# A change to a kernel

A Trainium2 kernel in Tile for eight cores. Each change is traced through the code before it is run; then its result is given, and at the end why.

## The inputs

From the reference program:

~~~python
kernel_name = 'mk_early_fusion_d1_tok_img512_r4_4e34ba'
~~~

The reference program's inputs, by name, type and shape, before any split over the cores:

~~~text
x: bfloat16 [8, 518, 518, 3]
txt: bfloat16 [8, 77, 128]
L0_tok_conv_w: bfloat16 [16, 16, 15, 128]
L0_tok_conv_b: bfloat16 [128]
L0_tok_gamma: bfloat16 [128]
L0_tok_beta: bfloat16 [128]
L0_tok_dense_w: bfloat16 [128, 128]
L0_tok_dense_b: bfloat16 [128]
L0_attn_W_in: bfloat16 [128, 1536]
L0_attn_b_in: bfloat16 [1536]
L0_attn_W_out: bfloat16 [512, 128]
L0_attn_b_out: bfloat16 [128]
L0_ffn_pos_w: bfloat16 [128, 1, 3]
L0_ffn_pos_b: bfloat16 [128]
L0_ffn_qkv_w: bfloat16 [384, 128]
L0_ffn_qkv_b: bfloat16 [384]
L0_ffn_wo_w: bfloat16 [128, 128]
L0_ffn_wo_b: bfloat16 [128]
~~~

## The kernel

This version passes the check below.

~~~python
import concourse.tile as tile
from concourse import mybir
F32 = mybir.dt.float32
BF = mybir.dt.bfloat16
Op = mybir.AluOpType
AF = mybir.ActivationFunctionType
T = 1101
NT = 9
G = 9
BIG = 64.0
def input_shard_spec():
    return {
        "x": (("core_a", "core_b", "hbm"), None, None, None),
        "txt": (("core_a", "core_b", "hbm"), None, None),
    }
def kernel(tc, ins, outs):
    nc = tc.nc
    V, S, P, TE = nc.vector, nc.scalar, nc.gpsimd, nc.tensor
    out = outs[0]
    def nt(i):
        return 128 if i < 8 else T - 1024
    with tc.sbuf_pool(name="const", bufs=1) as cp:
        ident = cp.tile([128, 128], BF, name="ident")
        V.memset(ident[:], 1.0)
        P.affine_select(out=ident[:], in_=ident[:], compare_op=Op.is_equal, fill=0.0, base=0, pattern=[[-1, 128]], channel_multiplier=1)
        identB = cp.tile([128, 128], BF, name="identB")
        V.tensor_scalar(out=identB[:], in0=ident[:], scalar1=BIG, scalar2=None, op0=Op.mult)
        identC = cp.tile([128, 128], BF, name="identC")
        V.tensor_scalar(out=identC[:], in0=ident[:], scalar1=2 * BIG, scalar2=None, op0=Op.mult)
        tri = cp.tile([128, 128], BF, name="tri")
        V.memset(tri[:], 0.0)
        P.affine_select(out=tri[:], in_=tri[:], compare_op=Op.is_ge, fill=-30000.0, base=0, pattern=[[1, 128]], channel_multiplier=-1)
        ones_r = cp.tile([1, 128], BF, name="ones_r")
        V.memset(ones_r[:], 1.0)
        onesd = cp.tile([128, 1], BF, name="onesd")
        V.memset(onesd[:], 1.0 / 128)
        cent = cp.tile([128, 128], BF, name="cent")
        V.tensor_scalar(out=cent[:], in0=ident[:], scalar1=-1.0 / 128, scalar2=None, op0=Op.add)
        neghalf = cp.tile([128, 16], F32, name="neghalf")
        V.memset(neghalf[:], -0.5)
        biasA = cp.tile([128, 1], F32, name="biasA")
        V.memset(biasA[:], -BIG)
        biasC = cp.tile([128, 1], F32, name="biasC")
        V.memset(biasC[:], -2 * BIG)
        h2c = cp.tile([128, NT, 128], F32, name="h2c")
        x2T = cp.tile([128, 1112], BF, name="x2T")
        V.memset(x2T[:], 0.0)
        mine = cp.tile([128, NT, 128], BF, name="mine")
        V.memset(mine[:, 8, :], 0.0)
        win = cp.tile([128, 3, 8, 64], BF, name="win")
        for s in range(3):
            nc.scalar.dma_start(out=win[:, s], in_=ins["L0_attn_W_in"][:, :].rearrange("p (a s c) -> p s a c", s=3, c=64)[:, s])
        wout = cp.tile([128, 4, 128], BF, name="wout")
        nc.scalar.dma_start(out=wout[:], in_=ins["L0_attn_W_out"][:, :].rearrange("(j p) c -> p j c", p=128))
        bin4 = cp.tile([4, 3, 2, 64], BF, name="bin4")
        for s in range(3):
            nc.scalar.dma_start(out=bin4[:, s], in_=ins["L0_attn_b_in"][:].rearrange("(p a s d) -> p s a d", p=4, a=2, s=3)[:, s])
        bout = cp.tile([1, 128], BF, name="bout")
        nc.scalar.dma_start(out=bout[:], in_=ins["L0_attn_b_out"][:].unsqueeze(0))
        wd = cp.tile([128, 128], BF, name="wd")
        nc.scalar.dma_start(out=wd[:], in_=ins["L0_tok_dense_w"][:, :])
        rows = cp.tile([8, 128], BF, name="rows")
        vecs = ["L0_tok_conv_b", "L0_tok_gamma", "L0_tok_beta", "L0_ffn_pos_b"]
        for k, nme in enumerate(vecs):
            nc.scalar.dma_start(out=rows[k : k + 1, :], in_=ins[nme][:].unsqueeze(0))
        bd = cp.tile([1, 128], BF, name="bd")
        nc.scalar.dma_start(out=bd[:], in_=ins["L0_tok_dense_b"][:].unsqueeze(0))
        fqkv = cp.tile([128, 3, 128], BF, name="fqkv")
        nc.scalar.dma_start(out=fqkv[:], in_=ins["L0_ffn_qkv_w"][:, :].rearrange("(s o) c -> o s c", s=3))
        fb = cp.tile([1, 3, 128], BF, name="fb")
        nc.scalar.dma_start(out=fb[:].rearrange("p a b -> p (a b)"), in_=ins["L0_ffn_qkv_b"][:].unsqueeze(0))
        wo = cp.tile([128, 128], BF, name="wo")
        nc.scalar.dma_start(out=wo[:], in_=ins["L0_ffn_wo_w"][:, :])
        wob = cp.tile([1, 128], BF, name="wob")
        nc.scalar.dma_start(out=wob[:], in_=ins["L0_ffn_wo_b"][:].unsqueeze(0))
        pw = cp.tile([128, 3], BF, name="pw")
        nc.scalar.dma_start(out=pw[:], in_=ins["L0_ffn_pos_w"][:, :, :].rearrange("c a k -> c (a k)"))
        txt = cp.tile([77, 128], BF, name="txt")
        nc.scalar.dma_start(out=txt[:], in_=ins["txt"][0, :, :])
        colv = cp.tile([128, 4], F32, name="colv")
        colb = cp.tile([128, 4], BF, name="colb")
        c0b = cp.tile([128, 128], F32, name="c0b")
        c1b = cp.tile([128, 128], F32, name="c1b")
        c2b = cp.tile([128, 128], F32, name="c2b")
        Ac = cp.tile([128, 128], BF, name="Ac")
        qb = cp.tile([128, 3, 4], F32, name="qb")
        qbv = cp.tile([128, 4], BF, name="qbv")
        wp = cp.tile([128, 3, 2, 2, 4, 32], BF, name="wp")
        V.memset(wp[:], 0.0)
        wv = cp.tile([128, 3, 128], BF, name="wv")
        wT = cp.tile([128, 3, 128], BF, name="wT")
        woT = cp.tile([128, 128], BF, name="woT")
        qkb = cp.tile([128, 2, 2], F32, name="qkb")
        bvo = cp.tile([128, 1], BF, name="bvo")
        pwf = cp.tile([128, 3], F32, name="pwf")
        pwq = cp.tile([128, 3], F32, name="pwq")
        fbp = cp.tile([1, 2, 2, 4, 32], BF, name="fbp")
        V.memset(fbp[:], 0.0)
        wpu = cp.tile([128, 2, 2, 4, 32], BF, name="wpu")
        V.memset(wpu[:], 0.0)
        with tc.psum_pool(name="psA", bufs=2) as pa:
            def small(shape, dt=F32):
                return pa.tile(shape, dt, name="s", tag="s")
            p_ = small([128, 8], BF)
            TE.transpose(p_[:, 0:4], rows[0:4, :], ident[0:4, 0:4])
            V.tensor_copy(out=colv[:], in_=p_[:, 0:4])
            V.tensor_copy(out=colb[:], in_=p_[:, 0:4])
            A_ = cp.tile([128, 128], BF, name="A_")
            V.tensor_scalar(out=A_[:], in0=wd[:], scalar1=colv[:, 1:2], scalar2=None, op0=Op.mult)
            p_ = small([128, 128])
            TE.matmul(p_[:], lhsT=cent[:], rhs=A_[:], start=True, stop=True)
            V.tensor_copy(out=Ac[:], in_=p_[:])
            p_ = small([128, 128])
            TE.matmul(p_[:], lhsT=colb[:, 2:3].to_broadcast([128, 128]), rhs=wd[:], start=True, stop=False)
            TE.matmul(p_[:], lhsT=ones_r[:], rhs=bd[:], start=False, stop=True)
            V.tensor_copy(out=c0b[:], in_=p_[:])
            p_ = small([128, 3, 4], BF)
            for s in range(3):
                TE.transpose(p_[:, s, :], bin4[:, s].rearrange('p a d -> p (a d)'), ident[0:4, 0:4])
            V.tensor_copy(out=qb[:], in_=p_[:])
            V.tensor_copy(out=qbv[:], in_=p_[:, 2, :])
            p_ = small([128, 128])
            for j in range(4):
                TE.matmul(p_[:], lhsT=qbv[:, j : j + 1].to_broadcast([128, 128]), rhs=wout[:, j, :], start=(j == 0), stop=False)
            TE.matmul(p_[:], lhsT=ones_r[:], rhs=bout[:], start=False, stop=True)
            V.tensor_copy(out=c1b[:], in_=p_[:])
            p_ = small([128, 4, 128], BF)
            for s in range(3):
                TE.transpose(p_[:, s, :], fqkv[:, s, :], ident[:])
            TE.transpose(p_[:, 3, :], wo[:], ident[:])
            V.tensor_copy(out=wT[:], in_=p_[:, 0:3, :])
            V.tensor_copy(out=woT[:], in_=p_[:, 3, :])
            V.tensor_copy(out=pwf[:], in_=pw[:])
            V.tensor_scalar(out=pwf[:, 1:2], in0=pwf[:, 1:2], scalar1=1.0, scalar2=None, op0=Op.add)
            sc = 128.0 ** -0.5
            V.tensor_scalar(out=pwq[:], in0=pwf[:], scalar1=sc, scalar2=None, op0=Op.mult)
            for k in range(3):
                V.tensor_scalar(out=wv[:, k, :], in0=wT[:, 2, :], scalar1=pwf[:, k : k + 1], scalar2=None, op0=Op.mult)
                for qk in range(2):
                    V.tensor_scalar(
                        out=wp[:, k, qk].rearrange("p g h s -> p (g h) s")[:, :, 0:16],
                        in0=wT[:, qk, :].rearrange("p (h d) -> p h d", d=16),
                        scalar1=(pwq if qk == 0 else pwf)[:, k : k + 1], scalar2=None, op0=Op.mult)
            for qk in range(2):
                V.tensor_copy(out=wpu[:, qk].rearrange("p g h s -> p (g h) s")[:, :, 0:16], in_=wT[:, qk, :].rearrange("p (h d) -> p h d", d=16))
                V.tensor_copy(out=fbp[:, qk].rearrange("p g h s -> p (g h) s")[:, :, 0:16], in_=fb[:, qk, :].rearrange("p (h d) -> p h d", d=16))
            p_ = small([128, 5])
            for qk in range(2):
                for g in range(2):
                    o = p_[:, qk * 2 + g : qk * 2 + g + 1]
                    TE.matmul(o, lhsT=wpu[:, qk, g].rearrange("p h s -> p (h s)"), rhs=colb[:, 3:4], start=True, stop=False)
                    TE.matmul(o, lhsT=fbp[:, qk, g].rearrange("p h s -> p (h s)"), rhs=ones_r[:, 0:1], start=False, stop=True)
            TE.matmul(p_[:, 4:5], lhsT=wT[:, 2, :], rhs=colb[:, 3:4], start=True, stop=False)
            TE.matmul(p_[:, 4:5], lhsT=fb[:, 2, :], rhs=ones_r[:, 0:1], start=False, stop=True)
            V.tensor_scalar(out=qkb[:, 0, :], in0=p_[:, 0:2], scalar1=sc, scalar2=None, op0=Op.mult)
            V.tensor_copy(out=qkb[:, 1, :], in_=p_[:, 2:4])
            V.tensor_copy(out=bvo[:], in_=p_[:, 4:5])
            p_ = small([128, 128])
            TE.matmul(p_[:], lhsT=bvo[:].to_broadcast([128, 128]), rhs=woT[:], start=True, stop=False)
            TE.matmul(p_[:], lhsT=ones_r[:], rhs=wob[:], start=False, stop=True)
            V.tensor_copy(out=c2b[:], in_=p_[:])
            with tc.sbuf_pool(name="act1", bufs=1) as ap, tc.sbuf_pool(name="wk1", bufs=3) as wk:
                h = ap.tile([128, NT, 128], F32, name="h")
                r1 = ap.tile([128, NT, 128], F32, name="r1")
                with tc.sbuf_pool(name="conv", bufs=1) as vp, tc.sbuf_pool(name="convx", bufs=2) as xp:
                    ws = []
                    cw = ins["L0_tok_conv_w"]
                    for s in range(5):
                        w_ = vp.tile([54, 18, 128], BF, name=f"ws{s}")
                        (P if s % 2 else V).memset(w_[:], 0.0)
                        off, u0 = ((1, 1), (0, 1), (2, 1), (1, 0), (1, 2))[s]
                        for c in range(3):
                            (nc.sync, nc.gpsimd)[c % 2].dma_start(
                                out=w_[off * 3 + c : off * 3 + c + 46 : 3, u0 : u0 + 16, :],
                                in_=cw[:, :, s * 3 + c, :].rearrange("u v d -> v u d"))
                        ws.append(w_)
                    weff = vp.tile([54, 18, 128], BF, name="weff")
                    for lo, n in ((0, 12), (12, 6)):
                        pb = pa.tile([128, 12, 128], F32, name="big", tag="big")
                        for u in range(0, n, 4):
                            m = min(4, n - u)
                            for s in range(5):
                                TE.matmul(pb[0:54, u : u + m, :], lhsT=ident[0:54, 0:54], rhs=ws[s][:, lo + u : lo + u + m, :], start=(s == 0), stop=(s == 4))
                        S.copy(out=weff[:, lo : lo + n, :], in_=pb[0:54, 0:n, :])
                    XT = vp.tile([54, 32, 514], BF, name="XT")
                    V.memset(XT[:, :, 0:1], 0.0)
                    x = ins["x"]
                    for r in range(4):
                        xt = xp.tile([128, 1544], BF, name="xt")
                        V.memset(xt[:, 0:4], 0.0)
                        nc.sync.dma_start(out=xt[:, 3:1542], in_=x[0, r * 128 : (r + 1) * 128, 0:513, :].rearrange("h w c -> h (w c)"))
                        for g in range(4):
                            pt = small([54, 8, 128], BF)
                            for k in range(8):
                                b = 48 * (g * 8 + k)
                                TE.transpose(pt[:, k, :], xt[:, b : b + 54], ident[:])
                            (V.tensor_copy if g % 2 else S.copy)(out=XT[:, g * 8 : g * 8 + 8, 1 + r * 128 : 129 + r * 128], in_=pt[:])
                    xr = vp.tile([1, 1544], BF, name="xr")
                    V.memset(xr[:, 0:4], 0.0)
                    nc.sync.dma_start(out=xr[:, 3:1542], in_=x[0, 512:513, 0:513, :].rearrange("h w c -> h (w c)"))
                    pt = small([54, 32])
                    for k in range(32):
                        TE.matmul(pt[:, k : k + 1], lhsT=xr[:, 48 * k : 48 * k + 54], rhs=ones_r[:, 0:1], start=True, stop=True)
                    V.tensor_copy(out=XT[:, :, 513:514], in_=pt[:].unsqueeze(2))
                    yT = vp.tile([128, 1024], BF, name="yT")
                    sq = vp.tile([128, 1024], BF, name="sq")
                    for hf in range(2):
                        py = small([128, 512])
                        for u in range(18):
                            r0 = hf * 256 + u
                            rhs = XT[:, :, r0 : r0 + 241 : 16].rearrange("p w r -> p r w")
                            TE.matmul(py[:], lhsT=weff[:, u, :], rhs=rhs, start=(u == 0), stop=(u == 17))
                        S.activation(out=yT[:, hf * 512 : hf * 512 + 512], in_=py[:], func=AF.Identity, bias=colv[:, 0:1])
                        pc = small([128, 512])
                        TE.matmul(pc[:], lhsT=cent[:], rhs=yT[:, hf * 512 : hf * 512 + 512], start=True, stop=True)
                        S.activation(out=sq[:, hf * 512 : hf * 512 + 512], in_=pc[:], func=AF.Square)
                    pv = small([128, 8])
                    for i in range(8):
                        TE.matmul(pv[:, i : i + 1], lhsT=sq[:, i * 128 : i * 128 + 128], rhs=onesd[:], start=True, stop=True)
                    rs = vp.tile([128, 8], F32, name="rs")
                    V.tensor_scalar(out=rs[:], in0=pv[:], scalar1=1e-3, scalar2=None, op0=Op.add)
                    P.tensor_tensor(out=rs[:], in0=rs[:], in1=neghalf[:, 0:8], op=Op.pow)
                    for i in range(8):
                        ph = small([128, 128])
                        TE.matmul(ph[:], lhsT=yT[:, i * 128 : i * 128 + 128], rhs=Ac[:], start=True, stop=True)
                        V.scalar_tensor_tensor(out=h[:, i, :], in0=ph[:], scalar=rs[:, i : i + 1], in1=c0b[:], op0=Op.mult, op1=Op.add)
                    V.tensor_copy(out=h[0:77, 8, :], in_=txt[:])
                x1T = ap.tile([128, NT * 128], BF, name="x1T")
                V.memset(x1T[:, T:], 0.0)
                QT = ap.tile([128, 4, NT * 128], BF, name="QT")
                KT = ap.tile([128, 4, NT * 128], BF, name="KT")
                V1 = ap.tile([128, NT, 8, 65], BF, name="V1")
                V.memset(V1[:, :, :, 64:65], 1.0)
                def ln(src, n, dst):
                    st = wk.tile([128, 6], F32, name="st")
                    mv = wk.tile([128, 2], F32, name="mv")
                    rr = wk.tile([128, 1], F32, name="rr")
                    V.bn_stats(st[:n], src)
                    V.bn_aggr(mv[:n], st[:n])
                    V.tensor_scalar(out=rr[:n], in0=mv[:n, 1:2], scalar1=1e-5, scalar2=None, op0=Op.add)
                    P.tensor_tensor(out=rr[:n], in0=rr[:n], in1=neghalf[:n, 0:1], op=Op.pow)
                    V.tensor_scalar(out=dst, in0=src, scalar1=mv[:n, 0:1], scalar2=rr[:n, 0:1], op0=Op.subtract, op1=Op.mult)
                for i in range(NT):
                    n = nt(i)
                    x1 = wk.tile([128, 128], BF, name="x1")
                    ln(h[:n, i, :], n, x1[:n])
                    pt = small([128, 128], BF)
                    TE.transpose(pt[:, :n], x1[:n, :], ident[:n, :n])
                    V.tensor_copy(out=x1T[:, i * 128 : i * 128 + n], in_=pt[:, :n])
                    P.tensor_tensor(out=r1[:n, i, :], in0=h[:n, i, :], in1=x1[:n], op=Op.add)
                    P.tensor_tensor(out=r1[:n, i, :], in0=r1[:n, i, :], in1=c1b[:n], op=Op.add)
                for j in range(4):
                    for s, dst in ((0, QT), (1, KT)):
                        pb = pa.tile([128, 1536], F32, name="big", tag="big")
                        for c, n in ((0, 512), (512, 512), (1024, 128)):
                            TE.matmul(pb[:, c : c + n], lhsT=win[:, s, 2 * j : 2 * j + 2, :].rearrange('p a d -> p (a d)'), rhs=x1T[:, c : c + n], start=True, stop=True)
                        if s == 0:
                            S.activation(out=dst[:, j, :], in_=pb[:, 0:1152], func=AF.Identity, bias=qb[:, s, j : j + 1])
                        else:
                            V.tensor_scalar(out=dst[:, j, :], in0=pb[:, 0:1152], scalar1=qb[:, s, j : j + 1], scalar2=None, op0=Op.add)
                for i in range(NT):
                    n = nt(i)
                    pv = small([128, 8, 64])
                    TE.matmul(pv[:n], lhsT=x1T[:, i * 128 : i * 128 + n], rhs=win[:, 2], start=True, stop=True)
                    (V.tensor_copy if i % 2 else S.copy)(out=V1[:n, i, :, 0:64], in_=pv[:n])
                for i in range(NT):
                    n = nt(i)
                    hp = (8, 4, 4, 2, 2, 2, 1, 1, 1)[i]
                    on = wk.tile([128, 8, 64], BF, name="on")
                    for hg in range(2):
                        po = small([128, 4, 65])
                        m = min(hp, 4)
                        for h0 in range(0, 4, m):
                            pb = pa.tile([128, 12, 128], F32, name="big", tag="big")
                            for hh in range(m):
                                j, a = h0 + hh, hg
                                for kt in range(i + 1):
                                    o = pb[:, hh * (i + 1) + kt, 0:n]
                                    TE.matmul(o, lhsT=KT[64 * a : 64 * a + 64, j, kt * 128 : kt * 128 + 128], rhs=QT[64 * a : 64 * a + 64, j, i * 128 : i * 128 + n], start=True, stop=(kt < i))
                                    if kt == i:
                                        TE.matmul(o, lhsT=ident[:], rhs=tri[:, 0:n], start=False, stop=True)
                            nb = m * (i + 1)
                            pe = wk.tile([128, 12, 128], BF, name="pe")
                            S.activation(out=pe[:, 0:nb, 0:n], in_=pb[:, 0:nb, 0:n], func=AF.Exp, scale=0.125)
                            for hh in range(m):
                                hd = 2 * (h0 + hh) + hg
                                for kt in range(i + 1):
                                    kn = nt(kt)
                                    TE.matmul(po[:n, h0 + hh, :], lhsT=pe[:kn, hh * (i + 1) + kt, 0:n], rhs=V1[:kn, kt, hd, :], start=(kt == 0), stop=(kt == i))
                        rc = wk.tile([128, 4, 1], F32, name="rc")
                        V.reciprocal(out=rc[:n], in_=po[:n, :, 64:65])
                        V.tensor_tensor(out=on[:n].rearrange('p (j a) d -> p a j d', a=2)[:, hg], in0=po[:n, :, 0:64], in1=rc[:n].to_broadcast([n, 4, 64]), op=Op.mult)
                    pt = small([128, 4, 128], BF)
                    for j in range(4):
                        TE.transpose(pt[:, j, :n], on[:n, 2 * j : 2 * j + 2, :].rearrange('p a d -> p (a d)'), ident[:n, :n])
                    oT = wk.tile([128, 4, 128], BF, name="oT")
                    V.tensor_copy(out=oT[:, :, :n], in_=pt[:, :, :n])
                    pw_ = small([128, 128])
                    for j in range(4):
                        TE.matmul(pw_[:n], lhsT=oT[:, j, :n], rhs=wout[:, j, :], start=(j == 0), stop=(j == 3))
                    h2 = wk.tile([128, 128], F32, name="h2")
                    V.tensor_tensor(out=h2[:n], in0=pw_[:n], in1=r1[:n, i, :], op=Op.add)
                    P.tensor_tensor(out=h2c[:n, i, :], in0=h2[:n], in1=c2b[:n], op=Op.add)
                    x2 = wk.tile([128, 128], BF, name="x2")
                    ln(h2[:n], n, x2[:n])
                    pt = small([128, 128], BF)
                    TE.transpose(pt[:, :n], x2[:n, :], ident[:n, :n])
                    V.tensor_copy(out=x2T[:, 1 + i * 128 : 1 + i * 128 + n], in_=pt[:, :n])
            QT2 = cp.tile([128, 8, 1104], BF, name="QT2")
            P.memset(QT2[:], 0.0)
            KT2 = cp.tile([128, 2, G, 123], BF, name="KT2")
            V2 = cp.tile([128, G, 8, 17], BF, name="V2")
            V.memset(V2[:, :, :, 16:17], 1.0)
            for g in range(2):
                pb = pa.tile([128, 1536], F32, name="big", tag="big")
                for c, n in ((0, 512), (512, 512), (1024, 77)):
                    for k in range(3):
                        TE.matmul(pb[:, c : c + n], lhsT=wp[:, k, 0, g].rearrange("p h s -> p (h s)"), rhs=x2T[:, c + k : c + k + n], start=(k == 0), stop=(k == 2))
                for hh in range(4):
                    sl = slice(32 * hh, 32 * hh + 16)
                    if hh % 2:
                        S.activation(out=QT2[sl, g * 4 + hh, 0:T], in_=pb[sl, 0:T], func=AF.Identity, bias=qkb[sl, 0, g : g + 1])
                    else:
                        V.tensor_scalar(out=QT2[sl, g * 4 + hh, 0:T], in0=pb[sl, 0:T], scalar1=qkb[sl, 0, g : g + 1], scalar2=None, op0=Op.add)
                pb = pa.tile([128, 3, 512], F32, name="big", tag="big")
                for c in range(G):
                    for k in range(3):
                        TE.matmul(pb[:, c // 3, (c % 3) * 123 : (c % 3) * 123 + 123], lhsT=wp[:, k, 1, g].rearrange("p h s -> p (h s)"),
                                  rhs=x2T[:, c + k : c + k + 9 * 122 + 1 : 9], start=(k == 0), stop=(k == 2))
                V.tensor_scalar(out=KT2[:, g].rearrange("p (a b) e -> p a (b e)", a=3), in0=pb[:, :, 0:369], scalar1=qkb[:, 1, g : g + 1], scalar2=None, op0=Op.add)
            for c in range(G):
                pv = small([128, 8, 16])
                for k in range(3):
                    TE.matmul(pv[:123], lhsT=x2T[:, c + k : c + k + 9 * 122 + 1 : 9], rhs=wv[:, k, :], start=(k == 0), stop=(k == 2))
                (V.tensor_copy if c % 2 else S.copy)(out=V2[:123, c, :, 0:16], in_=pv[:123])
        with tc.psum_pool(name="psB", bufs=1) as pbp, tc.sbuf_pool(name="wk2", bufs=3) as wk, tc.manual_schedule(engines={mybir.EngineType.PE, mybir.EngineType.Activation, mybir.EngineType.DVE}):
            nk = [123 if c < 3 else 122 for c in range(G)]
            units = [(i, hd) for i in range(NT) for hd in range(8)]
            U = len(units)
            Ls, l9s, cds, tbs, nbs, Ms, tps, PTs, paccs, vas, tp9s, PT9s = ({} for _ in range(12))
            def qs_(u):
                i, hd = units[u]
                return QT2[:, hd, i * 128 : i * 128 + nt(i)]
            def fill(u, b):
                L = Ls[u, b] = pbp.tile([128, 492], F32, name=f"L{b}", tag=f"L{b}", bufs=2)
                i, hd = units[u]
                TE.matmul(L[: nt(i), :], lhsT=qs_(u), rhs=KT2[:, hd // 4, 4 * b : 4 * b + 4, :], start=True, stop=True)
            def fill9(u):
                i, hd = units[u]
                l9 = l9s[u // 4] = pbp.tile([128, 4, 128], F32, name="l9", tag="l9", bufs=1)
                for k in range(4):
                    TE.matmul(l9[: nt(i), k, 0:123], lhsT=qs_(u + k), rhs=KT2[:, hd // 4, 8, :], start=True, stop=True)
            def cmax(u, c):
                i, hd = units[u]
                n = nt(i)
                if u not in cds:
                    cds[u] = wk.tile([128, G, 8], F32, name="cd")
                if c < 8:
                    V.max(cds[u][:n, c, :], Ls[u, c // 4][:n, (c % 4) * 123 : (c % 4) * 123 + nk[c]])
                else:
                    V.max(cds[u][:n, 8, :], l9s[u // 4][:n, hd % 4, 0 : nk[8]])
            def merge(u, step):
                i, hd = units[u]
                n = nt(i)
                cf = cds[u][:n].rearrange("p a b -> p (a b)")
                if step == 0:
                    if hd == 0:
                        tbs[i] = wk.tile([128, 8, 8], F32, name="tb")
                        vas[i] = wk.tile([128, 8, 8], F32, name="va")
                    V.max(vas[i][:n, hd], cf)
                elif step == 1:
                    V.match_replace(cf, vas[i][:n, hd], cf, -3.0e38)
                elif step == 2:
                    V.max(tbs[i][:n, hd, :], cf)
                else:
                    nb = nbs[u] = wk.tile([128, 1], F32, name="nb")
                    V.scalar_tensor_tensor(out=nb[:n], in0=vas[i][:n, hd, 0:1], scalar=2.0 ** -20, in1=tbs[i][:n, hd, 7:8], op0=Op.mult, op1=Op.subtract)
            def mask9(u):
                i, hd = units[u]
                n = nt(i)
                M9 = Ms[u, 9] = wk.tile([128, 4, 123], BF, name="M9")
                V.tensor_tensor(out=M9[:n], in0=l9s[u // 4][:n, :, 0:123], in1=tbs[i][:n, hd - 3 : hd + 1, 7:8].to_broadcast([n, 4, 123]), op=Op.is_ge)
            def sign(u, b):
                n = nt(units[u][0])
                M = Ms[u, b] = wk.tile([128, 492], BF, name="M", bufs=6)
                S.activation(out=M[:n], in_=Ls[u, b][:n, :], func=AF.Sign, bias=nbs[u][:n, 0:1])
            def tfill(u, b):
                i, hd = units[u]
                n = nt(i)
                tp = tps[u, b] = pbp.tile([128, 4, 128], F32, name="tp", tag="tp", bufs=2)
                for cc in range(4):
                    if b < 2:
                        c = 4 * b + cc
                        TE.matmul(tp[:123, cc, 0:n], lhsT=Ms[u, b][:n, cc * 123 : cc * 123 + 123], rhs=identB[:n, :n], start=True, stop=False)
                        TE.matmul(tp[:123, cc, 0:n], lhsT=KT2[:, hd // 4, c, :], rhs=qs_(u), start=False, stop=True)
                    else:
                        TE.matmul(tp[:123, cc, 0:n], lhsT=Ms[u, 9][:n, cc, :], rhs=identC[:n, :n], start=True, stop=False)
                        TE.matmul(tp[:123, cc, 0:n], lhsT=KT2[:, hd // 4, 8, :], rhs=qs_(u - 3 + cc), start=False, stop=True)
            def texp(u, b):
                n = nt(units[u][0])
                PT = PTs[u, b] = wk.tile([128, 4, 128], BF, name="PT", bufs=10)
                S.activation(out=PT[:123, :, 0:n], in_=tps[u, b][:123, :, 0:n], func=AF.Exp, bias=(biasA if b < 2 else biasC)[:123])
            def pv_(u, b):
                i, hd = units[u]
                n = nt(i)
                if hd == 0 and b == 0:
                    paccs[i] = pbp.tile([128, 8, 17], F32, name="pacc", tag="pacc", bufs=1)
                    TE.matmul(paccs[i][:n].rearrange("p a b -> p (a b)"), lhsT=ident[:, :n], rhs=zer[:], start=True, stop=False)
                for cc in range(4):
                    c = 4 * b + cc if b < 2 else 8
                    h_ = hd if b < 2 else hd - 3 + cc
                    TE.matmul(paccs[i][:n, h_, :], lhsT=PTs[u, b][: nk[c], cc, 0:n], rhs=V2[: nk[c], c, h_, :],
                              start=False, stop=(hd == 7 and b == 2 and cc == 3))
            ons, pts = {}, {}
            zer = wk.tile([128, 136], BF, name='zer', bufs=1)
            V.memset(zer[:], 0.0)
            def keep(i):
                n = nt(i)
                TE.matmul(paccs[i][:n].rearrange("p a b -> p (a b)"), lhsT=ident[:, :n], rhs=zer[:], start=False, stop=False)
            def finish_(i, step):
                n = nt(i)
                if step == 0:
                    pacc = paccs[i]
                    rc = wk.tile([128, 8, 1], F32, name="rc")
                    V.reciprocal(out=rc[:n], in_=pacc[:n, :, 16:17])
                    on = ons[i] = wk.tile([128, 8, 16], BF, name="on")
                    V.tensor_tensor(out=on[:n], in0=pacc[:n, :, 0:16], in1=rc[:n].to_broadcast([n, 8, 16]), op=Op.mult)
                elif step == 1:
                    pt = pts[i] = pbp.tile([128, 128], BF, name="pt", tag="pacc", bufs=1)
                    TE.transpose(pt[:, :n], ons[i][:n].rearrange("p a b -> p (a b)"), ident[:n, :n])
                elif step == 4:
                    oT = ons[i] = wk.tile([128, 128], BF, name="oT")
                    S.copy(out=oT[:, :n], in_=pts[i][:, :n])
                elif step == 2:
                    pf = pts[i] = pbp.tile([128, 128], F32, name="pf", tag="pacc", bufs=1)
                    TE.matmul(pf[:n], lhsT=ons[i][:, :n], rhs=woT[:], start=True, stop=True)
                else:
                    V.tensor_tensor(out=mine[:n, i, :], in0=pts[i][:n], in1=h2c[:n, i, :], op=Op.add)
            jobs = []
            for u in range(U):
                jobs += [(u, 0), (u, 1)]
                if u % 4 == 3:
                    jobs.append((u, 2))
            for b in range(2):
                fill(0, b)
            fill9(0)
            for b in range(2):
                fill(1, b)
            for c in range(9):
                cmax(0, c)
            pend = []
            done_tile, fin = None, []
            pvq = []
            def flush():
                while pvq:
                    pv_(*pvq.pop(0))
            for u in range(U):
                nx = u + 1 < U
                last = u % 4 == 3
                merge(u, 0)
                if nx:
                    cmax(u + 1, 0 if last else 8)
                merge(u, 1)
                if nx:
                    cmax(u + 1, 1 if last else 0)
                merge(u, 2)
                if nx:
                    cmax(u + 1, 2 if last else 1)
                merge(u, 3)
                r, ti = u % 8, u // 8 - 1
                if r == 1 and u > 8:
                    finish_(ti, 0)
                if r == 2 and u > 8:
                    finish_(ti, 1)
                if r == 3 and u > 8:
                    finish_(ti, 3)
                if last:
                    mask9(u)
                    if nx:
                        fill9(u + 1)
                for b in range(2):
                    sign(u, b)
                    if u + 2 < U:
                        fill(u + 2, b)
                if nx:
                    for c in range(3 if last else 2, 8):
                        cmax(u + 1, c)
                if last and nx:
                    cmax(u + 1, 8)
                if r == 2 and u > 8:
                    finish_(ti, 4)
                for b in (0, 1, 2) if last else (0, 1):
                    if len(pend) == 2:
                        texp(*pend[0])
                        tfill(u, b)
                        pvq.append(pend.pop(0))
                        if r not in (1, 2) or u < 8:
                            flush()
                    else:
                        tfill(u, b)
                    pend.append((u, b))
                if r == 2 and u > 8:
                    finish_(ti, 2)
                if u > 1 and r not in (0, 1, 2):
                    for _ in range(0):
                        keep(units[u - 1][0])
            while pend:
                texp(*pend[0])
                pv_(*pend.pop(0))
            for st in (0, 1, 4, 2, 3):
                finish_(NT - 1, st)
        every = cp.tile([128, 8, NT * 128], BF, name="every")
        with tc.collective(replica_groups=[list(range(8))], shared_outs=[every[:]], sems=1) as cc:
            (recv,) = cc.sems
            cc.remote_dma_broadcast_einops(every[:], mine[:].rearrange("p a b -> p (a b)"), remote_sem=recv, repeat="R p f -> S p R f")
            cc.wait_inc(recv, 16, acquire=[every[:]])
        ev = every[:].rearrange("p b (t c) -> p b t c", c=128)
        for b in range(8):
            eng = (nc.sync, nc.scalar)[b % 2]
            eng.dma_start(out=out[b, 0:1024, :].rearrange("(t p) c -> p t c", p=128), in_=ev[:, b, 0:8, :])
            eng.dma_start(out=out[b, 1024:T, :], in_=ev[0:77, b, 8, :])
~~~

## The check

Each version is built for the chip and then run in the instruction-level simulator with its race detector on. The run must end, and the outputs must be finite and agree with the reference within bounds. A version can fail by a data race, a semaphore race, a deadlock, NaN or inf, wrong values, a read of memory that it has not written, or a refusal by the build. The simulator fills memory that was never written with NaN and refuses most reads of bytes that still belong to an earlier tile. Tile gives a tile its slot at its first write; tiles of one tag take their slots in the order in which the code first writes them, while other ready work may be reordered; a deadlock over slots is found when the kernel is built.

## Change 1, to the kernel above

~~~diff
--- before.py
+++ after.py
@@ -1,7 +1,9 @@
+import concourse.bass as bass
 import concourse.tile as tile
 from concourse import mybir
 F32 = mybir.dt.float32
 BF = mybir.dt.bfloat16
+I32 = mybir.dt.int32
 Op = mybir.AluOpType
 AF = mybir.ActivationFunctionType
 T = 1101
@@ -29,9 +31,25 @@
         V.tensor_scalar(out=identC[:], in0=ident[:], scalar1=2 * BIG, scalar2=None, op0=Op.mult)
         tri = cp.tile([128, 128], BF, name="tri")
         V.memset(tri[:], 0.0)
-        P.affine_select(out=tri[:], in_=tri[:], compare_op=Op.is_ge, fill=-30000.0, base=0, pattern=[[1, 128]], channel_multiplier=-1)
+        P.affine_select(out=tri[:], in_=tri[:], compare_op=Op.is_ge, fill=-8.0e9, base=0, pattern=[[1, 128]], channel_multiplier=-1)
         ones_r = cp.tile([1, 128], BF, name="ones_r")
         V.memset(ones_r[:], 1.0)
+        onesb = cp.tile([128, 1], BF, name="onesb")
+        V.memset(onesb[:], 1.0)
+        onA = cp.tile([128, NT, 8, 16], BF, name="onA")
+        P.memset(onA[:, 8], 0.0)
+        vaA = cp.tile([128, NT, 8, 8], F32, name="vaA")
+        P.memset(vaA[:, 8], 1.0)
+        tbA = cp.tile([128, NT, 8, 8], F32, name="tbA")
+        P.memset(tbA[:, 8], 0.0)
+        sgA = cp.tile([128, NT, 8, 2], F32, name="sgA")
+        P.memset(sgA[:, 8], -476.0)
+        c9A = cp.tile([128, NT, 8], F32, name="c9A")
+        P.memset(c9A[:, 8], 0.0)
+        c9t = cp.tile([128, 4, 64], F32, name='c9t')
+        P.memset(c9t[:], 0.0)
+        uid = cp.tile([1, 72], F32, name="uid")
+        P.iota(uid[:], pattern=[[1, 72]], base=1, channel_multiplier=0, allow_small_or_imprecise_dtypes=True)
         onesd = cp.tile([128, 1], BF, name="onesd")
         V.memset(onesd[:], 1.0 / 128)
         cent = cp.tile([128, 128], BF, name="cent")
@@ -43,6 +61,7 @@
         biasC = cp.tile([128, 1], F32, name="biasC")
         V.memset(biasC[:], -2 * BIG)
         h2c = cp.tile([128, NT, 128], F32, name="h2c")
+        P.memset(h2c[:, 8, :], 0.0)
         x2T = cp.tile([128, 1112], BF, name="x2T")
         V.memset(x2T[:], 0.0)
         mine = cp.tile([128, NT, 128], BF, name="mine")
@@ -306,7 +325,7 @@
                     pt = small([128, 128], BF)
                     TE.transpose(pt[:, :n], x2[:n, :], ident[:n, :n])
                     V.tensor_copy(out=x2T[:, 1 + i * 128 : 1 + i * 128 + n], in_=pt[:, :n])
-            QT2 = cp.tile([128, 8, 1104], BF, name="QT2")
+            QT2 = cp.tile([128, 8, 1152], BF, name="QT2")
             P.memset(QT2[:], 0.0)
             KT2 = cp.tile([128, 2, G, 123], BF, name="KT2")
             V2 = cp.tile([128, G, 8, 17], BF, name="V2")
@@ -328,12 +347,13 @@
                         TE.matmul(pb[:, c // 3, (c % 3) * 123 : (c % 3) * 123 + 123], lhsT=wp[:, k, 1, g].rearrange("p h s -> p (h s)"),
                                   rhs=x2T[:, c + k : c + k + 9 * 122 + 1 : 9], start=(k == 0), stop=(k == 2))
                 V.tensor_scalar(out=KT2[:, g].rearrange("p (a b) e -> p a (b e)", a=3), in0=pb[:, :, 0:369], scalar1=qkb[:, 1, g : g + 1], scalar2=None, op0=Op.add)
+            P.memset(KT2[:, :, 3:9, 122:123], 0.0)
             for c in range(G):
                 pv = small([128, 8, 16])
                 for k in range(3):
                     TE.matmul(pv[:123], lhsT=x2T[:, c + k : c + k + 9 * 122 + 1 : 9], rhs=wv[:, k, :], start=(k == 0), stop=(k == 2))
                 (V.tensor_copy if c % 2 else S.copy)(out=V2[:123, c, :, 0:16], in_=pv[:123])
-        with tc.psum_pool(name="psB", bufs=1) as pbp, tc.sbuf_pool(name="wk2", bufs=3) as wk, tc.manual_schedule(engines={mybir.EngineType.PE, mybir.EngineType.Activation, mybir.EngineType.DVE}):
+        with tc.psum_pool(name="psB", bufs=1) as pbp, tc.sbuf_pool(name="wk2", bufs=3) as wk, tc.sbuf_pool(name="fk", bufs=1) as fk, tc.manual_schedule(engines={mybir.EngineType.PE, mybir.EngineType.Activation, mybir.EngineType.DVE}):
             nk = [123 if c < 3 else 122 for c in range(G)]
             units = [(i, hd) for i in range(NT) for hd in range(8)]
             U = len(units)
@@ -365,8 +385,8 @@
                 cf = cds[u][:n].rearrange("p a b -> p (a b)")
                 if step == 0:
                     if hd == 0:
-                        tbs[i] = wk.tile([128, 8, 8], F32, name="tb")
-                        vas[i] = wk.tile([128, 8, 8], F32, name="va")
+                        tbs[i] = tbA[:, i]
+                        vas[i] = vaA[:, i]
                     V.max(vas[i][:n, hd], cf)
                 elif step == 1:
                     V.match_replace(cf, vas[i][:n, hd], cf, -3.0e38)
@@ -374,16 +394,20 @@
                     V.max(tbs[i][:n, hd, :], cf)
                 else:
                     nb = nbs[u] = wk.tile([128, 1], F32, name="nb")
-                    V.scalar_tensor_tensor(out=nb[:n], in0=vas[i][:n, hd, 0:1], scalar=2.0 ** -20, in1=tbs[i][:n, hd, 7:8], op0=Op.mult, op1=Op.subtract)
+                    V.scalar_tensor_tensor(out=nb[:n], in0=vas[i][:n, hd, 0:1], scalar=2.0 ** -23, in1=tbs[i][:n, hd, 7:8], op0=Op.mult, op1=Op.subtract)
             def mask9(u):
                 i, hd = units[u]
                 n = nt(i)
                 M9 = Ms[u, 9] = wk.tile([128, 4, 123], BF, name="M9")
                 V.tensor_tensor(out=M9[:n], in0=l9s[u // 4][:n, :, 0:123], in1=tbs[i][:n, hd - 3 : hd + 1, 7:8].to_broadcast([n, 4, 123]), op=Op.is_ge)
+                P.tensor_tensor(out=c9t[:n, :, 0:61], in0=M9[:n, :, 0:61], in1=M9[:n, :, 61:122], op=Op.add)
+                for k in (32, 16, 8, 4, 2):
+                    P.tensor_tensor(out=c9t[:n, :, 0:k], in0=c9t[:n, :, 0:k], in1=c9t[:n, :, k : 2 * k], op=Op.add)
+                P.tensor_tensor(out=c9A[:n, i, hd - 3 : hd + 1].unsqueeze(2), in0=c9t[:n, :, 0:1], in1=c9t[:n, :, 1:2], op=Op.add)
             def sign(u, b):
                 n = nt(units[u][0])
                 M = Ms[u, b] = wk.tile([128, 492], BF, name="M", bufs=6)
-                S.activation(out=M[:n], in_=Ls[u, b][:n, :], func=AF.Sign, bias=nbs[u][:n, 0:1])
+                S.activation(out=M[:n], in_=Ls[u, b][:n, :], func=AF.Sign, bias=nbs[u][:n, 0:1], accum_out=sgA[:n, units[u][0], units[u][1], b : b + 1])
             def tfill(u, b):
                 i, hd = units[u]
                 n = nt(i)
@@ -412,6 +436,79 @@
                     TE.matmul(paccs[i][:n, h_, :], lhsT=PTs[u, b][: nk[c], cc, 0:n], rhs=V2[: nk[c], c, h_, :],
                               start=False, stop=(hd == 7 and b == 2 and cc == 3))
             ons, pts = {}, {}
+            RE = (mybir.EngineType.PE, mybir.EngineType.Activation, mybir.EngineType.DVE)
+            def redo(i, hd):
+                n = 128
+                if isinstance(i, int) and i == 8:
+                    pass
+                one = slice if isinstance(i, int) else None
+                if one:
+                    qs = QT2[:, hd, i * 128 : i * 128 + 128]
+                    kt = lambda c0, m: KT2[:, hd // 4, c0 : c0 + m, :]
+                    vt = lambda c: V2[: nk[c], c, hd, :]
+                    od, oa, hc, mo = onA[:, i, hd, :], onA[:, i].rearrange("p a b -> p (a b)"), h2c[:, i, :], mine[:, i, :]
+                else:
+                    i_, hd_, g_, u_ = i
+                    qs = QT2[:].rearrange("p a b -> p (a b)")[:, bass.ds(hd, 128)]
+                    kt = lambda c0, m: KT2[:].rearrange("p g a b -> p g (a b)")[:, bass.ds(g_, 1), c0 * 123 : (c0 + m) * 123].rearrange("p g b -> p (g b)")
+                    vt = lambda c: V2[: nk[c], c, bass.ds(hd_, 1), :].rearrange("p a b -> p (a b)")
+                    od = onA[:].rearrange("p t a b -> p (t a) b")[:, bass.ds(u_, 1), :].rearrange("p a b -> p (a b)")
+                    oa = onA[:].rearrange("p t a b -> p t (a b)")[:, bass.ds(i_, 1), :].rearrange("p a b -> p (a b)")
+                    hc = h2c[:, bass.ds(i_, 1), :].rearrange("p a b -> p (a b)")
+                    mo = mine[:, bass.ds(i_, 1), :].rearrange("p a b -> p (a b)")
+                Lf = fk.tile([128, G * 123], F32, name="Lf")
+                for c0, m in ((0, 4), (4, 4), (8, 1)):
+                    pl = pbp.tile([128, 492], F32, name="pl", tag="tp", bufs=2)
+                    TE.matmul(pl[:, 0 : m * 123], lhsT=qs, rhs=kt(c0, m), start=True, stop=True)
+                    V.tensor_copy(out=Lf[:, c0 * 123 : (c0 + m) * 123], in_=pl[:, 0 : m * 123])
+                V.memset(Lf[:].rearrange("p (a b) -> p a b", b=123)[:, 3:9, 122:123], -3.0e38)
+                m8 = fk.tile([128, 2, 8], F32, name="m8")
+                V.max(m8[:, 0, :], Lf[:])
+                Lw = fk.tile([128, G * 123], F32, name="Lw")
+                V.match_replace(Lw[:], m8[:, 0, :], Lf[:], -3.0e38)
+                V.max(m8[:, 1, :], Lw[:])
+                nm = fk.tile([128, 1], F32, name="nm")
+                V.tensor_scalar(out=nm[:], in0=m8[:, 0, 0:1], scalar1=-1.0, scalar2=None, op0=Op.mult)
+                Ef = fk.tile([128, G * 123], F32, name="Ef")
+                S.activation(out=Ef[:], in_=Lf[:], func=AF.Exp, bias=nm[:, 0:1])
+                Pf = fk.tile([128, G, 123], BF, name="Pf")
+                V.scalar_tensor_tensor(out=Pf[:].rearrange("p a b -> p (a b)"), in0=Lf[:], scalar=m8[:, 1, 7:8], in1=Ef[:], op0=Op.is_ge, op1=Op.mult)
+                PTf = fk.tile([128, G, 128], BF, name="PTf")
+                for c0, m in ((0, 8), (8, 1)):
+                    pl = pbp.tile([128, 8, 128], BF, name="plt", tag="L0", bufs=2)
+                    for c in range(m):
+                        TE.transpose(pl[:123, c, :], Pf[:, c0 + c, :], ident[:])
+                    V.tensor_copy(out=PTf[:123, c0 : c0 + m, :], in_=pl[:123, 0:m, :])
+                po = pbp.tile([128, 17], F32, name="pof", tag="pacc", bufs=1)
+                for c in range(G):
+                    TE.matmul(po[:], lhsT=PTf[: nk[c], c, :], rhs=vt(c), start=(c == 0), stop=(c == G - 1))
+                rf = fk.tile([128, 1], F32, name="rf")
+                V.reciprocal(out=rf[:], in_=po[:, 16:17])
+                V.tensor_scalar(out=od, in0=po[:, 0:16], scalar1=rf[:, 0:1], scalar2=None, op0=Op.mult)
+                of = fk.tile([128, 128], BF, name="of")
+                V.tensor_copy(out=of[:], in_=oa)
+                pt = pbp.tile([128, 128], BF, name="ptf", tag="L1", bufs=2)
+                TE.transpose(pt[:], of[:], ident[:])
+                oT = fk.tile([128, 128], BF, name="oTf")
+                V.tensor_copy(out=oT[:], in_=pt[:])
+                pf = pbp.tile([128, 128], F32, name="pff", tag="L1", bufs=2)
+                TE.matmul(pf[:], lhsT=oT[:], rhs=woT[:], start=True, stop=True)
+                V.tensor_tensor(out=mo, in0=pf[:], in1=hc, op=Op.add)
+            def redo_listed(k):
+                ld = lambda r, mx: nc.values_load(vi[0:1, r, k : k + 1], engines=RE, min_val=0, max_val=mx)
+                with tc.If(cnt > k):
+                    redo((ld(0, 8), ld(1, 7), ld(2, 1), ld(3, 71)), ld(4, 7 * 1152 + 1024))
+                    if k < 3:
+                        redo_listed(k + 1)
+                    else:
+                        with tc.If(cnt > 4):
+                            for i in range(NT):
+                                hit = nc.values_load(fi[0:1, 72 + i : 73 + i], engines=RE)
+                                with tc.If(hit > 0):
+                                    for hd in range(8):
+                                        one = nc.values_load(fi[0:1, i * 8 + hd : i * 8 + hd + 1], engines=RE)
+                                        with tc.If(one > 0):
+                                            redo(i, hd)
             zer = wk.tile([128, 136], BF, name='zer', bufs=1)
             V.memset(zer[:], 0.0)
             def keep(i):
@@ -423,7 +520,7 @@
                     pacc = paccs[i]
                     rc = wk.tile([128, 8, 1], F32, name="rc")
                     V.reciprocal(out=rc[:n], in_=pacc[:n, :, 16:17])
-                    on = ons[i] = wk.tile([128, 8, 16], BF, name="on")
+                    on = ons[i] = onA[:, i]
                     V.tensor_tensor(out=on[:n], in0=pacc[:n, :, 0:16], in1=rc[:n].to_broadcast([n, 8, 16]), op=Op.mult)
                 elif step == 1:
                     pt = pts[i] = pbp.tile([128, 128], BF, name="pt", tag="pacc", bufs=1)
@@ -468,8 +565,6 @@
                     cmax(u + 1, 2 if last else 1)
                 merge(u, 3)
                 r, ti = u % 8, u // 8 - 1
-                if r == 1 and u > 8:
-                    finish_(ti, 0)
                 if r == 2 and u > 8:
                     finish_(ti, 1)
                 if r == 3 and u > 8:
@@ -487,6 +582,8 @@
                         cmax(u + 1, c)
                 if last and nx:
                     cmax(u + 1, 8)
+                if r == 1 and u > 8:
+                    finish_(ti, 0)
                 if r == 2 and u > 8:
                     finish_(ti, 4)
                 for b in (0, 1, 2) if last else (0, 1):
@@ -501,14 +598,43 @@
                     pend.append((u, b))
                 if r == 2 and u > 8:
                     finish_(ti, 2)
-                if u > 1 and r not in (0, 1, 2):
-                    for _ in range(0):
-                        keep(units[u - 1][0])
             while pend:
                 texp(*pend[0])
                 pv_(*pend.pop(0))
             for st in (0, 1, 4, 2, 3):
                 finish_(NT - 1, st)
+            rf = wk.tile([128, 3, NT, 8], F32, name="rf")
+            V.scalar_tensor_tensor(out=rf[:, 0], in0=vaA[:, :, :, 0], scalar=-1.0, in1=tbA[:, :, :, 7], op0=Op.mult, op1=Op.is_ge)
+            V.tensor_tensor(out=rf[:, 2], in0=sgA[:, :, :, 0], in1=sgA[:, :, :, 1], op=Op.add)
+            V.scalar_tensor_tensor(out=rf[:, 1], in0=vaA[:, :, :, 0], scalar=15.0, in1=rf[:, 0], op0=Op.is_gt, op1=Op.max)
+            V.scalar_tensor_tensor(out=rf[:, 0], in0=c9A[:], scalar=2.0, in1=rf[:, 2], op0=Op.mult, op1=Op.add)
+            rfb = wk.tile([128, NT * 8], BF, name="rfb")
+            V.scalar_tensor_tensor(out=rfb[:].rearrange("p (a b) -> p a b", b=8), in0=rf[:, 0], scalar=-952.0, in1=rf[:, 1], op0=Op.not_equal, op1=Op.max)
+            tot = pbp.tile([1, 72], F32, name="tot", tag="l9", bufs=1)
+            TE.matmul(tot[:], lhsT=onesb[:], rhs=rfb[:], start=True, stop=True)
+            ff = wk.tile([1, 96], F32, name="ff")
+            V.tensor_scalar(out=ff[:, 0:72], in0=tot[:], scalar1=0.5, scalar2=None, op0=Op.is_gt)
+            V.tensor_reduce(out=ff[:, 81:82], in_=ff[:, 0:72], axis=mybir.AxisListType.X, op=Op.add)
+            fi = wk.tile([1, 82], I32, name="fi")
+            V.tensor_copy(out=fi[:, 81:82], in_=ff[:, 81:82])
+            fl = wk.tile([1, 72], F32, name="fl")
+            V.tensor_tensor(out=fl[:], in0=ff[:, 0:72], in1=uid[:], op=Op.mult)
+            V.max(ff[:, 82:90], fl[:])
+            cnt = nc.values_load(fi[0:1, 81:82], engines=RE)
+            with tc.If(cnt > 0):
+                V.tensor_reduce(out=ff[:, 72:81], in_=ff[:, 0:72].rearrange("p (a b) -> p a b", b=8), axis=mybir.AxisListType.X, op=Op.max)
+                V.tensor_copy(out=fi[:, 0:81], in_=ff[:, 0:81])
+                vi = wk.tile([1, 5, 8], I32, name="vi")
+                V.tensor_scalar(out=ff[:, 82:90], in0=ff[:, 82:90], scalar1=1.0, scalar2=1.0, op0=Op.max, op1=Op.subtract)
+                V.tensor_copy(out=vi[:, 3, :], in_=ff[:, 82:90])
+                V.tensor_scalar(out=vi[:, 1, :], in0=vi[:, 3, :], scalar1=7, scalar2=None, op0=Op.bitwise_and)
+                V.tensor_scalar(out=vi[:, 0, :], in0=vi[:, 3, :], scalar1=3, scalar2=None, op0=Op.logical_shift_right)
+                V.tensor_scalar(out=vi[:, 2, :], in0=vi[:, 1, :], scalar1=2, scalar2=None, op0=Op.logical_shift_right)
+                qo = wk.tile([1, 2, 8], F32, name="qo")
+                V.tensor_scalar(out=qo[:, 0, :], in0=vi[:, 1, :], scalar1=1152.0, scalar2=None, op0=Op.mult)
+                V.tensor_scalar(out=qo[:, 1, :], in0=vi[:, 0, :], scalar1=128.0, scalar2=None, op0=Op.mult)
+                V.tensor_tensor(out=vi[:, 4, :], in0=qo[:, 0, :], in1=qo[:, 1, :], op=Op.add)
+                redo_listed(0)
         every = cp.tile([128, 8, NT * 128], BF, name="every")
         with tc.collective(replica_groups=[list(range(8))], shared_outs=[every[:]], sems=1) as cc:
             (recv,) = cc.sems
~~~

### Trace

**1. Hunks in order.**
- Imports `bass`; adds `I32`.
- `tri` fill goes from -30000 to -8.0e9.
- New const tiles: `onesb`, `onA`, `vaA`, `tbA`, `sgA`, `c9A`, `c9t`, `uid`. Plane 8 of `onA`, `vaA`, `tbA`, `sgA` and `c9A` and all of `c9t` are memset on GpSimd.
- `h2c[:, 8, :]` is zeroed.
- `QT2` widens from 1104 to 1152 columns.
- `KT2[:, :, 3:9, 122:123]` is zeroed after its writes.
- New SBUF pool `fk`, bufs=1.
- `merge` writes into `tbA`/`vaA`; epsilon 2^-20 becomes 2^-23.
- `mask9` gains a GpSimd count tree into `c9A`.
- `sign` gains `accum_out` into `sgA`.
- New `redo` and `redo_listed`, using PSUM tags tp, L0, L1, pacc.
- `finish_` step 0 writes `onA[:, i]` and moves later in the loop body; an empty `range(0)` loop goes.
- New tail: flags, `tot` on tag l9, `values_load`, nested `tc.If`.

**2. Mask fill.** Does -8.0e9 make inf or NaN? The matmul with `ident` adds finite products; 0 times -8e9 is 0. Exp gets about -1e9 after `scale=0.125` and yields 0. The diagonal stays unmasked because `is_ge` keeps equality, so the denominator is positive. Harmless.

**3. Are the planes written before they are read?** Tiles 0 to 7 have n = 128. `V.max(vas[i][:n, hd], cf)` runs for every unit, so `vaA` is full there, and `tbA` likewise through step 2. `sgA` gets b = 0 and 1 for all 72 units. `mask9` runs at u%4==3 and writes heads hd-3..hd, so each tile gets heads 0–3 and 4–7. Tile 8 has n = 77; partitions 77..127 hold the memsets. `onA` follows the same pattern through `finish_` step 0. Nothing is left as NaN.

**4. The count tree.** `c9t[:n, :, 0:61]` takes 0:61 plus 61:122, that is 122 columns = nk[8]. Columns 61..63 stay at the memset zero: k=32 writes 0:32 and reads 32:64, k=16 writes 0:16, and so on to k=2. The last line adds columns 0 and 1. The next call rewrites 0:61 in full. Each partition stays with one Q7 core, so the cross-core warning in the Trainium skill's GPSIMD page does not apply. All operands are SBUF. The M9 slot (3 buffers) now also waits for GpSimd, but these GpSimd operations wait only on DVE's mask and earlier GpSimd work; no cycle.

**5. Does the flag constant agree?** Two Sign sums cover 984 columns. With s of 16 selected there and 16-s in chunk 8, the total is 2s-984+2(16-s) = -952, the tested value. Chunks 3..7 each include a padded column 122. The new KT2 memset makes its logit 0, so it gives Sign(nb) = -1 for a positive threshold. Without a positive threshold the pads count as +1 and the unit is flagged. Pad rows give -476-476+0 = -952, with va=1, tb=0: -1≥0 false, 1>15 false. Not flagged.

**6. Can 2^-23 vanish?** For a positive threshold t in [2^e, 2^(e+1)), va ≥ t, so va·2^-23 ≥ 2^(e-23), one fp32 ulp of t. `nb` therefore lands at least one ulp below t in magnitude, and the 16th value signs +1. A close 17th, or a chunk with more than eight winners, changes the count and is flagged. The sums are small integers, exact in fp32, and `sgA` is F32.

**7. Moved step 0.** At u=8 the pending jobs (7,1) and (7,2) are exponentiated and flushed, since r=0; pacc of tile 0 is closed. At u=9, r=1, `finish_(0,0)` now follows the `cmax(10, …)` calls, whose fills were issued at u=8. The flush is withheld at r=1 and 2, so the next pacc writer is `pt` at u=10 step 1, later in code. PE does not need pacc's slot within u=9. For u=17 and u=65 the pattern repeats. DVE waits on nothing that needs this read first; the order holds.

**8. PSUM.** L0×2, L1×2, l9, tp×2, pacc = 8 banks. `plt` is 8·128·2 = 2048 B, one bank; `pl` is 1968 B; `tot`, `pof`, `ptf`, `pff` are smaller. All reuse existing tags, so no ninth bank. The last l9 tile has been read by mask9 before `tot`.

**9. SBUF.** `fk` is about 4428·3+2214+2304+small, near 19 KB. Const growth is about 10 KB, beside `every` at 18432 B and `QT2` at 18432 B. The conv-phase tiles are gone by then. Far from 208 KiB.

**10. Tail operands.** `scalar_tensor_tensor` takes [128,9,8] views on both inputs. `tot` is [1,72] from K=128 bf16, and flags 0/1 are exact. `ff[:, 81:82]` is the count, then `fi` is I32. `V.max(ff[:, 82:90], fl[:])` gives the eight largest unit numbers plus one; clamped and minus one inside the If. `fi[:, 81:82]` is written before `cnt` loads it; `fi[:, 0:81]` and all five `vi` rows are written before `redo_listed(0)`. `ff` columns 90..95 are never read.

**11. Indices in redo.** Unit 71 gives hd=7, i=8, g=1; offset 7·1152+1024 = 9088, and 9088+128 = 9216, the flat length of `QT2`. The zeroed tail gives logits 0 in pad rows, so softmax stays finite. `Lf` copies cover 492+492+123 = 1107; pads become -3e38. The transposes give [123,128]; PTf is read only to nk[c] ≤ 123. `V2[: nk[c], …]` is written. `h2c` pad rows are zero, so `mo` is finite. DVE instructions have at most one PSUM tensor input. Redoing two heads of one tile recomputes `mine` from the updated `onA`, so the final one is right.

**12. Control flow.** Could a register be missing on an engine? Instructions inside `redo` are only TE, S and V, and `RE` names exactly these. Registers nest: five per level over four levels, then hit and one. Whether the allocator fits that, and how the If joins waits for engines outside RE, is not in the printed lines; the Trainium skill does not say. The tiles made in the If are read only there. `mine` is read by the collective afterwards, and Tile tracks that access. Bitwise immediates on I32 vi use integers 7, 3 and 2, consistent with raw-bit mode.

**13. Weighing.** No certain fault emerged. The remaining exposure is at build: register pressure or an operand check in the nested Ifs; less likely, a race report around the branches. The riskiest new access is the dynamic `QT2` slice, closed by `QT2 = cp.tile([128, 8, 1152], …)` with its whole memset. Forecast: the version should pass.

Verdict before the run: it passes the check (chance of passing: 73 in 100).

### Result

The version was refused by the build.

~~~text
ValueError: Not enough space for pool "convx" with 6.0625 kb per partition, max_allocated=0 in MemoryType.SB. There was 5.5625 kb per partition left
Pool allocated at kernel.py:207
~~~

## Trying a fix

The message refuses pool `convx`: 6.0625 kb needed, 5.5625 kb left, so 0.5 kb (512 bytes) is missing. Its `xt` rows take 1544 x 2 = 3088 bytes, padded to 3104, and two buffers make 6208 bytes, 6.0625 kb. `const`, `act1`, `wk1` and `conv` are all open there. Change 1 added 9888 bytes to `const`: `onA`, `vaA`, `tbA` 2304 each, `c9t` 1024, `QT2` 768, `sgA` 576, `c9A` and `uid` 288 each, `onesb` 32. Together these lines overran the conv phase. A repair must take at least 512 bytes from `const`. `c9t` is scratch used only by `mask9`, inside the scope of `fk`, so placing it there frees 1024 bytes and keeps its zeroed columns. Any of the three large arrays could move too, but none needs to.

~~~diff
--- before.py
+++ after.py
@@ -47,6 +47,4 @@
         c9A = cp.tile([128, NT, 8], F32, name="c9A")
         P.memset(c9A[:, 8], 0.0)
-        c9t = cp.tile([128, 4, 64], F32, name='c9t')
-        P.memset(c9t[:], 0.0)
         uid = cp.tile([1, 72], F32, name="uid")
         P.iota(uid[:], pattern=[[1, 72]], base=1, channel_multiplier=0, allow_small_or_imprecise_dtypes=True)
@@ -358,4 +356,6 @@
             units = [(i, hd) for i in range(NT) for hd in range(8)]
             U = len(units)
+            c9t = fk.tile([128, 4, 64], F32, name="c9t")
+            P.memset(c9t[:], 0.0)
             Ls, l9s, cds, tbs, nbs, Ms, tps, PTs, paccs, vas, tp9s, PT9s = ({} for _ in range(12))
             def qs_(u):
~~~

With `c9t` out of `const`, the space left for `convx` becomes 6.5625 kb against 6.0625 kb, a margin of 512 bytes. `fk` grows by 1024 bytes after the 132128 bytes of the first-phase pools are released, where it and `wk2` need far less. The memset stays on GpSimd ahead of the first `mask9`, and the tile is touched by no other engine. What remains is a hidden fault in the nested branches or register loads, which this refusal came too early to show. Chance of passing: 80 in 100.

The patched version passed the check.

The run confirms that moving `c9t` into `fk` makes the pools fit, and that the new tail passes the check; the patched version was not run on a chip. The patch cures the fault and gives up no part of the change. "A repair must take at least 512 bytes from `const`" is too strong: the bytes could also come from another pool open at `convx`, or from `convx` itself.

## Why change 1 failed

The build sums every open pool at full size. At `convx` the failing version has `const` 81216, `act1` 39328, `wk1` 18816 and `conv` 67776 bytes open, 207136 in all. That sum fits the reported space only if `const` already holds tiles first used much later, such as `QT2` and `every`; the message states no such rule. Before the change, a margin of 9376 bytes beyond `convx` protected these lines.

On a chip. The build refuses this version, so no program exists and nothing reaches a chip.

The trace in hindsight. Step 9 went wrong: "The conv-phase tiles are gone by then. Far from 208 KiB." It took the peak to be in the tail, beside `fk`, and never summed the moment when `conv` and `convx` are open. Its growth of about 10 KB was right, but it was set against no total.

The printed code showed the crowded moment. `convx` is nested inside `const`, `act1`, `wk1` and `conv`. The five `ws` tiles with `weff` alone take 27648 bytes, and `XT` takes 32896. `every` and `QT2` come from `cp`, whose pool surrounds all of these. The open pools with `convx` make 213344 bytes, already above 208 KiB (212992 bytes).

Step 13 looked for a build refusal in register pressure and operand checks instead. The build stopped before the steps on flags, indices and PSUM tags could be tested. The patched version keeps those lines, apart from the place of `c9t`, and passed.

To carry over. When a change adds tiles to a pool that stays open around others, sum SBUF at the point where the open pools together are largest, counting every tile of the outer pool even if it is first used later.
